# Recurrence gate pre-activations split over two PSUM banks per column half, with a marker increment after certain waits

A Trainium2 kernel in raw Bass, reviewed for correctness before it was run.

## The reference

~~~python
import numpy as np
import jax
import jax.numpy as jnp
def _softmax(x, axis=-1):
    return jax.nn.softmax(x, axis=axis)
def _gelu(x):
    return jax.nn.gelu(x, approximate=True)
def _silu(x):
    return jax.nn.silu(x)
def _sigmoid(x):
    return jax.nn.sigmoid(x)
def _layernorm(x, axis=-1, eps=1e-05):
    m = jnp.mean(x, axis=axis, keepdims=True)
    v = jnp.var(x, axis=axis, keepdims=True)
    return (x - m) / jnp.sqrt(v + eps)
def _scatter_add(tgt, idx, src, axis=0):
    return tgt.at[idx].add(src)
def _segment_sum(src, seg, n):
    return jax.ops.segment_sum(src, seg, n)
kernel_name = 'mk_gnn_ffn_d1_gnn_r32_88c1e4'
def setup_inputs(seed: int=0):
    np.random.seed(seed)
    _w = jnp.asarray
    def _rec_inputs():
        import jax
        import jax.numpy as jnp
        _gk = jax.random.key(seed)
        x = -0.0002117 + 1 * jax.random.normal(jax.random.fold_in(_gk, 1), (3125, 256), jnp.float32)
        _s = jax.random.randint(jax.random.fold_in(_gk, 2), (25000,), 0, 3125, jnp.int32)
        _d = jax.random.randint(jax.random.fold_in(_gk, 3), (25000,), 0, 3125, jnp.int32)
        _loop = jnp.arange(3125, dtype=jnp.int32)
        src = jnp.concatenate([_s, _d, _loop])
        dst = jnp.concatenate([_d, _s, _loop])
        _o = jnp.argsort(dst, stable=True)
        src = src[_o]
        dst = dst[_o]
        return (x, src, dst)
    x, src, dst = _rec_inputs()
    def _L0_gnn_setup():
        import jax, jax.numpy as jnp
        import numpy as np
        N_NODES = 3125
        N_EDGES = 100000
        IN_CH = 256
        OUT_CH = 256
        key = jax.random.key(seed)
        k1, k2, k3, k4, k5 = jax.random.split(key, 5)
        x = jax.random.normal(k1, (N_NODES, IN_CH), dtype=jnp.float32)
        src = jax.random.randint(k2, (N_EDGES,), 0, N_NODES, dtype=jnp.int64)
        dst = jax.random.randint(k3, (N_EDGES,), 0, N_NODES, dtype=jnp.int64)
        bound = 1.0 / np.sqrt(IN_CH)
        weight = jax.random.uniform(k4, (IN_CH, OUT_CH), minval=-bound, maxval=bound, dtype=jnp.float32)
        bias = jax.random.uniform(k5, (OUT_CH,), minval=-bound, maxval=bound, dtype=jnp.float32)
        return {'x': x, 'src': src, 'dst': dst, 'weight': weight, 'bias': bias}
    _L0_gnn_all = _L0_gnn_setup()
    _L0_gnn_in = {k: v for k, v in _L0_gnn_all.items() if k in ('weight', 'bias')}
    del _L0_gnn_all
    def _L0_ffn_setup():
        import jax, jax.numpy as jnp
        import numpy as np
        from jax import lax
        key = jax.random.key(seed)
        B, T, I, H = (64, 64, 256, 256)
        ks = jax.random.split(key, 13)
        s = 1.0 / np.sqrt(H)
        def w(k, shape):
            return jax.random.uniform(k, shape, jnp.float32, -s, s)
        return {'x': jax.random.normal(ks[0], (B, T, I), jnp.float32), 'U_i': w(ks[1], (I, H)), 'V_i': w(ks[2], (H, H)), 'b_i': w(ks[3], (H,)), 'U_f': w(ks[4], (I, H)), 'V_f': w(ks[5], (H, H)), 'b_f': w(ks[6], (H,)), 'U_c': w(ks[7], (I, H)), 'V_c': w(ks[8], (H, H)), 'b_c': w(ks[9], (H,)), 'U_o': w(ks[10], (I, H)), 'V_o': w(ks[11], (H, H)), 'b_o': w(ks[12], (H,))}
    _L0_ffn_all = _L0_ffn_setup()
    _L0_ffn_in = {k: v for k, v in _L0_ffn_all.items() if k in ('U_i', 'V_i', 'b_i', 'U_f', 'V_f', 'b_f', 'U_c', 'V_c', 'b_c', 'U_o', 'V_o', 'b_o')}
    del _L0_ffn_all
    return {'x': x, 'src': src, 'dst': dst, 'L0_gnn_weight': _L0_gnn_in['weight'], 'L0_gnn_bias': _L0_gnn_in['bias'], 'L0_ffn_U_i': _L0_ffn_in['U_i'], 'L0_ffn_V_i': _L0_ffn_in['V_i'], 'L0_ffn_b_i': _L0_ffn_in['b_i'], 'L0_ffn_U_f': _L0_ffn_in['U_f'], 'L0_ffn_V_f': _L0_ffn_in['V_f'], 'L0_ffn_b_f': _L0_ffn_in['b_f'], 'L0_ffn_U_c': _L0_ffn_in['U_c'], 'L0_ffn_V_c': _L0_ffn_in['V_c'], 'L0_ffn_b_c': _L0_ffn_in['b_c'], 'L0_ffn_U_o': _L0_ffn_in['U_o'], 'L0_ffn_V_o': _L0_ffn_in['V_o'], 'L0_ffn_b_o': _L0_ffn_in['b_o']}
def reference(x, src, dst, L0_gnn_weight, L0_gnn_bias, L0_ffn_U_i, L0_ffn_V_i, L0_ffn_b_i, L0_ffn_U_f, L0_ffn_V_f, L0_ffn_b_f, L0_ffn_U_c, L0_ffn_V_c, L0_ffn_b_c, L0_ffn_U_o, L0_ffn_V_o, L0_ffn_b_o):
    import jax
    import jax.numpy as jnp
    def _L0_gnn_ref(x, src, dst, weight, bias):
        import jax, jax.numpy as jnp
        import numpy as np
        N_NODES = 3125
        N_EDGES = 100000
        IN_CH = 256
        OUT_CH = 256
        h = jnp.matmul(x, weight) + bias
        agg = jax.ops.segment_sum(h[src], dst, num_segments=N_NODES)
        deg = jax.ops.segment_sum(jnp.ones((src.shape[0],), dtype=h.dtype), dst, num_segments=N_NODES)
        deg = jnp.maximum(deg, 1.0)[:, None]
        return agg / deg
    def _L0_ffn_ref(x, U_i, V_i, b_i, U_f, V_f, b_f, U_c, V_c, b_c, U_o, V_o, b_o):
        import jax, jax.numpy as jnp
        import numpy as np
        from jax import lax
        B, T, _ = x.shape
        H = U_i.shape[1]
        xt = jnp.swapaxes(x, 0, 1)
        xi = xt @ U_i + b_i
        xf = xt @ U_f + b_f
        xg = xt @ U_c + b_c
        xo = xt @ U_o + b_o
        h0 = jnp.zeros((B, H), x.dtype)
        c0 = jnp.zeros((B, H), x.dtype)
        def step(carry, xs):
            h, c = carry
            xi_t, xf_t, xg_t, xo_t = xs
            i_t = jax.nn.sigmoid(xi_t + h @ V_i)
            f_t = jax.nn.sigmoid(xf_t + h @ V_f)
            g_t = jnp.tanh(xg_t + h @ V_c)
            o_t = jax.nn.sigmoid(xo_t + h @ V_o)
            c_new = h * c + i_t * g_t
            h_new = o_t * jnp.tanh(c_new)
            return ((h_new, c_new), h_new)
        (_, _), hs = lax.scan(step, (h0, c0), (xi, xf, xg, xo))
        return jnp.swapaxes(hs, 0, 1)
    x = x + _L0_gnn_ref(_layernorm(x, axis=-1), src, dst, L0_gnn_weight, L0_gnn_bias)
    x = x + _L0_ffn_ref(_layernorm(x, axis=-1)[None], L0_ffn_U_i, L0_ffn_V_i, L0_ffn_b_i, L0_ffn_U_f, L0_ffn_V_f, L0_ffn_b_f, L0_ffn_U_c, L0_ffn_V_c, L0_ffn_b_c, L0_ffn_U_o, L0_ffn_V_o, L0_ffn_b_o)[0]
    return x
_drawn_inputs = setup_inputs
def setup_inputs(seed=0):
    import zlib
    import numpy as np
    out = dict(_drawn_inputs(seed))
    spreads = {}
    factors = {'L0_ffn_V_i': 8.0,
     'L0_ffn_b_i': 22.853,
     'L0_ffn_V_c': 3.851,
     'L0_ffn_b_c': 7.032,
     'L0_ffn_V_o': 8.0,
     'L0_ffn_b_o': 8.0}
    for name, (base, spread) in spreads.items():
        noise = np.random.default_rng([zlib.crc32(name.encode()), seed]).standard_normal(out[name].shape)
        drawn = base * np.exp(spread * noise) if base else spread * noise
        out[name] = jnp.asarray(drawn.astype(out[name].dtype))
    for name, factor in factors.items():
        out[name] = (out[name] * factor).astype(out[name].dtype)
    return out
~~~

## The kernel before

This version failed with a data race:

~~~text
PsumBankConflict: PSUM bank conflict (core 0): DVE READ(ps_g0) and the earlier PE WRITE(ps_g0) both use PSUM bank 6, partitions 0-31, and nothing orders them: the earlier instruction is PE instruction #1469 and engine DVE is only synchronized with PE instructions through #1465. Two engines may not access one 2048-byte PSUM bank within the same 32-partition quadrant at the same time, reads included and whether or not their bytes overlap (here partitions 0-127 on PE and 0-127 on DVE): the bank is one single-ported RAM per partition and the hardware does not arbitrate. On trn2 the NEFF runs to completion and NRT reports TRAINIUM_NC_ERROR_TYPE_PSUM_COLLISION (NRT_EXEC_COMPLETED_WITH_ERR, code 1004), a colliding read can return corrupted data and a colliding Activation or DVE write is mostly dropped; measured for every pairing of a PE write, an Activation read or write and a DVE read or write in one block, clean across quadrants and across banks. Order the two with a semaphore wait, or put them on different banks. (neuron-cc's scheduler fences such pairs, in a pass concourse does not run; Tile serializes the accesses to each PSUM bank.)
Prior Instruction I-1224 :  PE Matmult out=[dt.float32@ps_g0_set+315:[[512, 128], [1, 63]]] in=[dt.float32@agg_set:R[PE_tmp_1212][[9567, 128], [1, 63]], dt.float32@V_sb_set+1408:[[1536, 128], [1, 128]]] start_tensor_calc=False stop_tensor_calc=True tile_size=(128, 128) tile_position=(0, 0)  update:S[o_ps0]++1
[cut]
~~~

~~~python
from contextlib import ExitStack
import concourse.bass as bass
from concourse import mybir
F32 = mybir.dt.float32
I32 = mybir.dt.int32
U32 = mybir.dt.uint32
ALU = mybir.AluOpType
ACT = mybir.ActivationFunctionType
AX_X = mybir.AxisListType.X
P = 128
EPS = 1e-5
GROUP_TILES = 4
WIN = 64
STEPS = 25
WARM_FROM = 10
STATE_TOL = 2.0 ** -20
def kernel_body(nc, x, src, dst, w_gnn, b_gnn, U_i, V_i, b_i, U_c, V_c, b_c, U_o, V_o, b_o, out):
    N, D = x.shape
    E = src.shape[0]
    H = U_i.shape[1]
    DH = D // P
    HH = H // P
    CHUNKS = N // STEPS
    GROUP = GROUP_TILES * P
    GROUPS = -(-E // GROUP)
    TAIL = E - (GROUPS - 1) * GROUP
    TAIL_P, TAIL_J = divmod(TAIL, GROUP_TILES)
    PASSES = -(-N // WIN)
    PAIRS = GROUPS // 2
    MT = 3 * HH
    BLOCK = 4
    COLS = [(0, (CHUNKS + 1) // 2), ((CHUNKS + 1) // 2, CHUNKS)]
    assert N == CHUNKS * STEPS and D == DH * P and H == HH * P and D == H and CHUNKS <= P and GROUPS <= P and GROUPS % 2 == 0
    z_dram = nc.dram_tensor("z_dram", (N, D), F32, kind="Internal").ap()
    win_dram = nc.dram_tensor("win_dram", (GROUPS, 2), F32, kind="Internal").ap()
    with ExitStack() as ctx:
        def sb(name, shape, dt=F32):
            return ctx.enter_context(nc.sbuf_tensor(name, shape, dt))
        def ps(name, shape, dt=F32):
            return ctx.enter_context(nc.psum_tensor(name, shape, dt))
        def sem(name):
            return ctx.enter_context(nc.semaphore(name))
        x_sb = sb("x_sb", [CHUNKS, STEPS, D])
        gx = sb("gx", [P, STEPS, MT, CHUNKS])
        z_sb = gx[0:CHUNKS, :, :, :].rearrange("p s m k -> p (s m k)")[:, 0:STEPS * D].rearrange(
            "p (s d) -> p s d", s=STEPS)
        agg = sb("agg", [P, DH + 1, N + WIN])
        SLOT = HH * CHUNKS
        h_all = agg[:, :, :].rearrange("p a n -> p (a n)")[:, 0:(STEPS + 1) * SLOT].rearrange(
            "p (s m k) -> p s m k", s=STEPS + 1, m=HH)
        c_all = sb("c_all", [P, STEPS + 1, HH, CHUNKS])
        c_flat = c_all[:, :, :, :].rearrange("p s m k -> p (s m k)")
        Z2T = 2 * DH * BLOCK * CHUNKS
        z2T = c_flat[:, 0:Z2T].rearrange("p (b d s k) -> p b d s k", b=2, d=DH, s=BLOCK)
        dst_rows = c_flat[0:GROUPS, Z2T:Z2T + GROUP].bitcast(I32)
        dst_rows_f = c_flat[0:GROUPS, Z2T + GROUP:Z2T + 2 * GROUP]
        onehot = c_flat[:, Z2T + 3 * GROUP:Z2T + 3 * GROUP + 2 * GROUP_TILES * WIN].rearrange(
            "p (b j n) -> p b j n", b=2, j=GROUP_TILES)
        inv = c_flat[:, Z2T + 4 * GROUP:Z2T + 4 * GROUP + N // 5]
        rows = sb("rows", [P, 2, GROUP_TILES, D])
        src_sb = sb("src_sb", [P, GROUPS, GROUP_TILES], I32)
        src_now = sb("src_now", [P, 2, GROUP_TILES], I32)
        dst_sb = sb("dst_sb", [P, GROUPS, GROUP_TILES], I32)
        rel = sb("rel", [P, GROUPS, GROUP_TILES])
        base_bc = sb("base_bc", [P, GROUPS])
        win = sb("win", [GROUPS, 2])
        win_max = sb("win_max", [GROUPS, 1])
        win_row = sb("win_row", [1, GROUPS, 2])
        base_i = sb("base_i", [1, GROUPS], I32)
        wide_f = sb("wide_f", [1, 1])
        wide_i = sb("wide_i", [1, 1], I32)
        iota = sb("iota", [P, WIN])
        ones = sb("ones", [P, P])
        ident = sb("ident", [P, P])
        w_sb = sb("w_sb", [P, DH, D])
        b_sb = sb("b_sb", [1, D])
        U_sb = sb("U_sb", [P, DH, 3, H])
        V_sb = sb("V_sb", [P, HH, 3, H])
        gb = sb("gb", [P, 3, HH])
        stats = sb("stats", [CHUNKS, STEPS, 6])
        mv = sb("mv", [CHUNKS, STEPS, 2])
        rstd = sb("rstd", [CHUNKS, STEPS])
        var_eps = sb("var_eps", [CHUNKS, STEPS])
        sd = sb("sd", [CHUNKS, STEPS])
        newton = sb("newton", [CHUNKS, STEPS])
        z2 = sb("z2", [CHUNKS, 2, D])
        pre = sb("pre", [P, 2, MT, COLS[0][1]])
        gate = sb("gate", [P, 2, MT, COLS[0][1]])
        ig = sb("ig", [P, 2, HH, COLS[0][1]])
        hc = sb("hc", [P, 2, HH, COLS[0][1]])
        tc = sb("tc", [P, 2, HH, COLS[0][1]])
        gap = U_sb[:, :, :, :].rearrange("p d n h -> p (d n h)")[:, 0:2 * HH * (CHUNKS - 1)].rearrange(
            "p (a m k) -> p a m k", a=2, m=HH)
        near = sb("near", [P, 1])
        far_f = sb("far_f", [1, 1])
        far_i = sb("far_i", [1, 1], I32)
        ps_agg = [ps(f"ps_agg{i}", [P, 512]) for i in range(2)]
        ps_x = [ps(f"ps_x{i}", [P, 512]) for i in range(2)]
        ps_t = [ps(f"ps_t{i}", [P, 512]) for i in range(2)]
        ps_g = [ps(f"ps_g{i}", [P, 512]) for i in range(2)]
        x_in = sem("x_in")
        edges_set = sem("edges_set")
        src_in = sem("src_in")
        dst_in = sem("dst_in")
        dst_rows_in = sem("dst_rows_in")
        weights_in = sem("weights_in")
        ident_zero = sem("ident_zero")
        consts = sem("consts")
        dve_seq = sem("dve_seq")
        z_ready = sem("z_ready")
        z_out = sem("z_out")
        win_ready = sem("win_ready")
        win_out = sem("win_out")
        base_in = sem("base_in")
        wide_ready = sem("wide_ready")
        rows_in = [sem(f"rows_in{i}") for i in range(2 * GROUP_TILES)]
        src_copied = sem("src_copied")
        rows_used = sem("rows_used")
        onehot_ready = sem("onehot_ready")
        agg_added = sem("agg_added")
        mean_ready = sem("mean_ready")
        weights_scaled = sem("weights_scaled")
        msg_ready = sem("msg_ready")
        z2_ready = sem("z2_ready")
        z2T_ps = sem("z2T_ps")
        z2T_ready = sem("z2T_ready")
        gx_ps = sem("gx_ps")
        gx_ready = sem("gx_ready")
        start_set = sem("start_set")
        start_ready = sem("start_ready")
        moved = sem("moved")
        x1_ready = sem("x1_ready")
        var_ready = sem("var_ready")
        sqrt_ready = sem("sqrt_ready")
        ig_ps = [sem(f"ig_ps{i}") for i in range(2)]
        o_ps = [sem(f"o_ps{i}") for i in range(2)]
        ig_pre = [sem(f"ig_pre{i}") for i in range(2)]
        o_pre = [sem(f"o_pre{i}") for i in range(2)]
        ig_gate = [sem(f"ig_gate{i}") for i in range(2)]
        o_gate = [sem(f"o_gate{i}") for i in range(2)]
        hc_ready = [sem(f"hc_ready{i}") for i in range(2)]
        ig_ready = [sem(f"ig_ready{i}") for i in range(2)]
        c_ready = [sem(f"c_ready{i}") for i in range(2)]
        tc_ready = [sem(f"tc_ready{i}") for i in range(2)]
        h_ready = [sem(f"h_ready{i}") for i in range(2)]
        near_ready = sem("near_ready")
        near_ps = sem("near_ps")
        far_ready = sem("far_ready")
        hT_ready = sem("hT_ready")
        out_ready = sem("out_ready")
        out_done = sem("out_done")
        WARM = STEPS - WARM_FROM
        ROUNDS = [(WARM_FROM, 0), (0, WARM), (0, WARM + STEPS)]
        DONE = WARM + 2 * STEPS
        N_WEIGHTS = 16 * 11
        block = ctx.enter_context(nc.Block())
        @block.sync
        def _(sp):
            x_rows = x.rearrange("(k s) d -> k s d", s=STEPS)
            sp.dma_start(x_sb[:, :, :], x_rows).then_inc(x_in, 16)
            sp.dma_start(dst_rows[0:GROUPS - 1, :], dst[0:(GROUPS - 1) * GROUP].rearrange("(g e) -> g e", e=GROUP)
                         ).then_inc(dst_rows_in, 16)
            sp.dma_start(dst_rows[GROUPS - 1:GROUPS, 0:TAIL], dst[E - TAIL:E].rearrange("(a e) -> a e", a=1)
                         ).then_inc(dst_rows_in, 16)
            sp.dma_start(dst_rows[GROUPS - 1:GROUPS, TAIL:GROUP],
                         dst[E - (GROUP - TAIL):E].rearrange("(a e) -> a e", a=1)).then_inc(dst_rows_in, 16)
            sp.wait_ge(edges_set, 2)
            for t_sb, t, s in ((dst_sb, dst, dst_in), (src_sb, src, src_in)):
                sp.dma_start(t_sb[:, 0:GROUPS - 1, :],
                             t[0:(GROUPS - 1) * GROUP].rearrange("(g p j) -> p g j", p=P, j=GROUP_TILES)
                             ).then_inc(s, 16)
                sp.dma_start(t_sb[0:TAIL_P, GROUPS - 1, :],
                             t[(GROUPS - 1) * GROUP:E - TAIL_J].rearrange("(p j) -> p j", j=GROUP_TILES)
                             ).then_inc(s, 16)
                sp.dma_start(t_sb[TAIL_P:TAIL_P + 1, GROUPS - 1, 0:TAIL_J],
                             t[E - TAIL_J:E].rearrange("(a j) -> a j", a=1)).then_inc(s, 16)
            sp.wait_ge(win_ready, 1)
            sp.dma_start(win_dram, win[:, :]).then_inc(win_out, 16)
            sp.wait_ge(win_out, 16)
            sp.dma_start(win_row[0:1, :, :], win_dram.rearrange("(a g) c -> a g c", a=1)).then_inc(base_in, 16)
            with nc.allow_non_contiguous_dma("window starts"):
                sp.dma_start(base_bc[:, :], win_dram[:, 0].partition_broadcast(P)).then_inc(base_in, 16)
            sp.wait_ge(z_ready, STEPS)
            sp.dma_start(z_dram.rearrange("(k s) d -> k s d", s=STEPS), z_sb).then_inc(z_out, 16)
            out_rows = out.rearrange("(k s) d -> k s d", s=STEPS)
            for b in range(0, STEPS, 5):
                sp.wait_ge(out_ready, b + 5)
                sp.dma_start(out_rows[:, b:b + 5, :], x_sb[:, b:b + 5, :]).then_inc(out_done, 16)
            sp.wait_ge(out_done, 16 * (STEPS // 5))
        def at_each_round(eng, run_round, count_near=None):
            for n, (first, done) in enumerate(ROUNDS):
                run_round(first, done, n + 1)
            if count_near:
                count_near()
            eng.wait_ge(far_ready, 1)
            far = eng.value_load(far_i[0:1, 0:1], min_val=0, max_val=1)
            with eng.If(far > 0):
                with eng.Fori(0, CHUNKS) as r:
                    run_round(0, r * STEPS + DONE, r + (len(ROUNDS) + 1))
        @block.gpsimd
        def _(pool):
            nc.gpsimd.memset(src_sb[:, :, :], 0).then_inc(edges_set, 1)
            nc.gpsimd.memset(dst_sb[:, :, :], -1).then_inc(edges_set, 1)
            nc.gpsimd.iota(iota[:, :], pattern=[[1, WIN]], base=0, channel_multiplier=0,
                           allow_small_or_imprecise_dtypes=True).then_inc(consts, 1)
            nc.gpsimd.memset(ones[:, :], 1.0).then_inc(consts, 1)
            nc.gpsimd.memset(ident[:, :], 0.0).then_inc(ident_zero, 1)
            pool.wait_ge(ident_zero, 1)
            nc.gpsimd.affine_select(out=ident[:, :], in_=ident[:, :], compare_op=ALU.not_equal, fill=1.0, base=0,
                                    pattern=[[-1, P]], channel_multiplier=1).then_inc(consts, 1)
            src_cols = src_sb[:, :, :].rearrange("p g j -> p (g j)")
            def gather(i, b, turn):
                if turn is not None:
                    pool.wait_ge(rows_used, 2 * turn + (b - 1))
                nc.gpsimd.tensor_copy(src_now[:, b, :], src_cols[:, bass.ds((2 * i + b) * GROUP_TILES, GROUP_TILES)]
                                      ).then_inc(src_copied, 1)
                pool.wait_ge(src_copied, 2 * (0 if turn is None else turn) + (b + 1))
                for j in range(GROUP_TILES):
                    pool.indirect_dma_start(
                        rows[:, b, j, :], None, z_dram,
                        bass.IndirectOffsetOnAxis(ap=src_now[:, b, j:j + 1].bitcast(U32), axis=0),
                    ).then_inc(rows_in[b * GROUP_TILES + j], 16)
            pool.wait_ge(src_in, 48)
            pool.wait_ge(z_out, 16)
            for b in range(2):
                gather(0, b, None)
            with pool.Fori(1, PAIRS) as i:
                for b in range(2):
                    gather(i, b, i)
            pool.wait_ge(wide_ready, 1)
            wide = pool.value_load(wide_i[0:1, 0:1], min_val=0, max_val=1)
            with pool.If(wide > 0):
                with pool.Fori(1, PASSES) as n:
                    with pool.Fori(0, PAIRS) as i:
                        for b in range(2):
                            gather(i, b, n * PAIRS + i)
            def run_round(first, done, starts):
                pool.wait_ge(start_ready, starts)
                with pool.Fori(first, STEPS) as s:
                    turn = s + (done - first)
                    for q, (c0, c1) in enumerate(COLS):
                        pool.wait_ge(h_ready[q], turn)
                        nc.gpsimd.tensor_tensor(hc[:, q, :, 0:c1 - c0], h_all[:, bass.ds(s, 1), :, c0:c1],
                                                c_all[:, bass.ds(s, 1), :, c0:c1], ALU.mult).then_inc(hc_ready[q], 1)
            at_each_round(pool, run_round)
        @block.scalar
        def _(act):
            for n, (U, V, b) in enumerate(((U_i, V_i, b_i), (U_c, V_c, b_c), (U_o, V_o, b_o))):
                act.dma_start(U_sb[:, :, n, :], U.rearrange("(a p) h -> p a h", p=P)).then_inc(weights_in, 16)
                act.dma_start(V_sb[:, :, n, :], V.rearrange("(a p) h -> p a h", p=P)).then_inc(weights_in, 16)
                with nc.allow_non_contiguous_dma("bias columns"):
                    act.dma_start(gb[:, n, :], b.rearrange("(a p) -> p a", p=P)).then_inc(weights_in, 16)
            act.dma_start(w_sb[:, :, :], w_gnn.rearrange("(a p) h -> p a h", p=P)).then_inc(weights_in, 16)
            act.dma_start(b_sb[:, :], b_gnn.rearrange("(a h) -> a h", a=1)).then_inc(weights_in, 16)
            def deviation(n, s0, s1):
                act.wait_ge(var_ready, n)
                nc.scalar.activation(sd[:, s0:s1], var_eps[:, s0:s1], ACT.Sqrt).then_inc(sqrt_ready, 1)
            deviation(1, 0, STEPS)
            act.wait_ge(weights_scaled, 7)
            tile = 0
            deviation(2, 0, BLOCK)
            for b0 in range(0, STEPS, BLOCK):
                nb = min(BLOCK, STEPS - b0)
                if b0 + nb < STEPS:
                    deviation(b0 // BLOCK + 3, b0 + nb, min(b0 + nb + BLOCK, STEPS))
                for m in range(MT):
                    act.wait_ge(gx_ps, tile + 1)
                    nc.scalar.activation(gx[:, b0:b0 + nb, m, :],
                                         ps_x[tile % 2][:, 0:nb * CHUNKS].rearrange("p (s k) -> p s k", s=nb),
                                         ACT.Identity, bias=gb[:, m // HH, m % HH:m % HH + 1]).then_inc(gx_ready, 1)
                    tile += 1
            def run_round(first, done, starts):
                with act.Fori(first, STEPS) as s:
                    turn = s + (done - first)
                    for q, (c0, c1) in enumerate(COLS):
                        n = c1 - c0
                        act.wait_ge(ig_pre[q], turn + 1)
                        nc.scalar.activation(gate[:, q, 0:2 * HH, 0:n], pre[:, q, 0:2 * HH, 0:n], ACT.Tanh
                                             ).then_inc(ig_gate[q], 1)
                        act.wait_ge(o_pre[q], turn + 1)
                        nc.scalar.activation(gate[:, q, 2 * HH:MT, 0:n], pre[:, q, 2 * HH:MT, 0:n], ACT.Tanh
                                             ).then_inc(o_gate[q], 1)
                        act.wait_ge(c_ready[q], turn + 1)
                        nc.scalar.activation(tc[:, q, :, 0:n], c_all[:, bass.ds(s + 1, 1), :, c0:c1], ACT.Tanh,
                                             scale=0.5).then_inc(tc_ready[q], 1)
            at_each_round(act, run_round)
        @block.tensor
        def _(pe):
            pe.wait_ge(consts, 3)
            def sum_edges(b, turn):
                for j in range(GROUP_TILES):
                    pe.wait_ge(rows_in[b * GROUP_TILES + j], 16 * turn + 16)
                pe.wait_ge(onehot_ready, 2 * turn + (b + 1))
                for d in range(DH + 1):
                    for j in range(GROUP_TILES):
                        lhs = rows[:, b, j, d * P:(d + 1) * P] if d < DH else ones[:, :]
                        mm = nc.tensor.matmul(ps_agg[b][:, d * WIN:(d + 1) * WIN], lhs, onehot[:, b, j, :],
                                              start=(j == 0), stop=(j == GROUP_TILES - 1))
                mm.then_inc(rows_used, 1)
            for b in range(2):
                sum_edges(b, 0)
            with pe.Fori(1, PAIRS) as i:
                for b in range(2):
                    pe.wait_ge(agg_added, 2 * i + (b - 1))
                    sum_edges(b, i)
            pe.wait_ge(wide_ready, 1)
            wide = pe.value_load(wide_i[0:1, 0:1], min_val=0, max_val=1)
            with pe.If(wide > 0):
                with pe.Fori(1, PASSES) as n:
                    with pe.Fori(0, PAIRS) as i:
                        for b in range(2):
                            turn = n * PAIRS + i
                            pe.wait_ge(agg_added, 2 * turn + (b - 1))
                            sum_edges(b, turn)
            pe.wait_ge(mean_ready, 1)
            pe.wait_ge(weights_scaled, 7)
            def message(s):
                if s >= 2:
                    pe.wait_ge(x1_ready, s - 1)
                for d in range(DH):
                    nc.tensor.matmul(ps_agg[s % 2][0:CHUNKS, 0:D], agg[:, d, s:N:STEPS], w_sb[:, d, :],
                                     start=(d == 0), stop=False)
                nc.tensor.matmul(ps_agg[s % 2][0:CHUNKS, 0:D], agg[0:1, DH, s:N:STEPS], b_sb[0:1, :],
                                 start=False, stop=True).then_inc(msg_ready, 1)
            def turn_z2(s):
                pe.wait_ge(z2_ready, s + 1)
                if s >= 2:
                    pe.wait_ge(z2T_ready, s - 1)
                for d in range(DH):
                    mm = nc.tensor.transpose(ps_t[s % 2][:, d * CHUNKS:(d + 1) * CHUNKS],
                                             z2[:, s % 2, d * P:(d + 1) * P], ident[0:CHUNKS, 0:CHUNKS])
                mm.then_inc(z2T_ps, 1)
            tile = 0
            def gates_x(b0):
                nonlocal tile
                nb = min(BLOCK, STEPS - b0)
                pe.wait_ge(z2T_ready, b0 + nb)
                for m in range(MT):
                    if tile >= 2:
                        pe.wait_ge(gx_ready, tile - 1)
                    for d in range(DH):
                        mm = nc.tensor.matmul(ps_x[tile % 2][:, 0:nb * CHUNKS],
                                              U_sb[:, d, m // HH, (m % HH) * P:(m % HH + 1) * P],
                                              z2T[:, (b0 // BLOCK) % 2, d, 0:nb, :].rearrange("p s k -> p (s k)"),
                                              start=(d == 0), stop=(d == DH - 1))
                    mm.then_inc(gx_ps, 1)
                    tile += 1
            for b0 in range(0, STEPS, BLOCK):
                for s in range(b0, min(b0 + BLOCK, STEPS)):
                    message(s)
                if b0 > 0:
                    gates_x(b0 - BLOCK)
                for s in range(b0, min(b0 + BLOCK, STEPS)):
                    turn_z2(s)
            gates_x((STEPS - 1) // BLOCK * BLOCK)
            def run_round(first, done, starts):
                pe.wait_ge(start_ready, starts)
                with pe.Fori(first, STEPS) as s:
                    turn = s + (done - first)
                    for q, (c0, c1) in enumerate(COLS):
                        pe.wait_ge(h_ready[q], turn)
                        for m in range(MT):
                            for d in range(HH):
                                mm = nc.tensor.matmul(ps_g[q][:, m * (c1 - c0):(m + 1) * (c1 - c0)],
                                                      V_sb[:, d, m // HH, (m % HH) * P:(m % HH + 1) * P],
                                                      h_all[:, bass.ds(s, 1), d, c0:c1],
                                                      start=(d == 0), stop=(d == HH - 1))
                            if m == 2 * HH - 1:
                                mm.then_inc(ig_ps[q], 1)
                        mm.then_inc(o_ps[q], 1)
            def count_near():
                pe.wait_ge(near_ready, 1)
                nc.tensor.matmul(ps_t[0][0:1, 0:1], near[:, :], ones[:, 0:1], start=True, stop=True
                                 ).then_inc(near_ps, 1)
            at_each_round(pe, run_round, count_near)
            for s in range(STEPS):
                if s >= 2:
                    pe.wait_ge(out_ready, s - 1)
                for d in range(HH):
                    mm = nc.tensor.transpose(ps_t[s % 2][0:CHUNKS, d * P:(d + 1) * P], h_all[:, s + 1, d, :],
                                             ident[:, :])
                mm.then_inc(hT_ready, 1)
        @block.vector
        def _(dve):
            seq = [0]
            def link(ins):
                seq[0] += 1
                ins.then_inc(dve_seq, 1)
                dve.wait_ge(dve_seq, seq[0])
            def norm_stats(s, t):
                link(nc.vector.bn_stats(stats[:, s, :], t))
                nc.vector.bn_aggr(mv[:, s, :], stats[:, s, :]).then_inc(dve_seq, 1)
                seq[0] += 1
            sqrts = [0]
            def inverse_deviation(s0, s1):
                ve, y, t = var_eps[:, s0:s1], rstd[:, s0:s1], newton[:, s0:s1]
                nc.vector.tensor_scalar(ve, mv[:, s0:s1, 1], EPS, None, ALU.add).then_inc(var_ready, 1)
                sqrts[0] += 1
                dve.wait_ge(sqrt_ready, sqrts[0])
                link(nc.vector.reciprocal(y, sd[:, s0:s1]))
                link(nc.vector.tensor_tensor(t, y, y, ALU.mult))
                link(nc.vector.tensor_tensor(t, t, ve, ALU.mult))
                link(nc.vector.tensor_scalar(t, t, -0.5, 1.5, ALU.mult, ALU.add))
                link(nc.vector.tensor_tensor(y, y, t, ALU.mult))
            dve.wait_ge(x_in, 16)
            for s in range(STEPS):
                norm_stats(s, x_sb[:, s, :])
            dve.wait_ge(dve_seq, seq[0])
            inverse_deviation(0, STEPS)
            for s in range(STEPS):
                nc.vector.tensor_scalar(z_sb[:, s, :], x_sb[:, s, :], mv[:, s, 0:1], rstd[:, s:s + 1],
                                        ALU.subtract, ALU.mult).then_inc(z_ready, 1)
            dve.wait_ge(dst_rows_in, 48)
            link(nc.vector.tensor_copy(dst_rows_f[:, :], dst_rows[:, :]))
            link(nc.vector.tensor_reduce(win[:, 0:1], dst_rows_f[:, :], AX_X, ALU.min))
            link(nc.vector.tensor_reduce(win_max[:, :], dst_rows_f[:, :], AX_X, ALU.max))
            link(nc.vector.tensor_tensor(win_max[:, :], win_max[:, :], win[:, 0:1], ALU.subtract))
            nc.vector.tensor_scalar(win[:, 1:2], win_max[:, :], float(WIN), None, ALU.is_ge).then_inc(win_ready, 1)
            nc.vector.memset(agg[:, :, :], 0.0).then_inc(dve_seq, 1)
            seq[0] += 1
            dve.wait_ge(dve_seq, seq[0])
            dve.wait_ge(base_in, 32)
            link(nc.vector.tensor_reduce(wide_f[:, :], win_row[0:1, :, 1], AX_X, ALU.max))
            nc.vector.tensor_copy(wide_i[:, :], wide_f[:, :]).then_inc(wide_ready, 1)
            link(nc.vector.tensor_copy(base_i[:, :], win_row[0:1, :, 0]))
            dve.wait_ge(dst_in, 48)
            link(nc.vector.tensor_tensor(rel[:, :, :], dst_sb[:, :, :],
                                         base_bc[:, :].unsqueeze(2).to_broadcast([P, GROUPS, GROUP_TILES]),
                                         ALU.subtract))
            dve.wait_ge(consts, 1)
            def targets(i, b):
                nc.vector.tensor_tensor(
                    onehot[:, b, :, :], iota[:, :].unsqueeze(1).to_broadcast([P, GROUP_TILES, WIN]),
                    rel[:, bass.ds(2 * i + b, 1), :].rearrange("p a j -> p (a j)").unsqueeze(2).to_broadcast(
                        [P, GROUP_TILES, WIN]),
                    ALU.is_equal).then_inc(onehot_ready, 1)
            def add_sums(i, b, turn):
                base = dve.value_load(base_i[0:1, bass.ds(2 * i + b, 1)], min_val=0, max_val=N)
                dve.wait_ge(rows_used, 2 * turn + (b + 1))
                nc.vector.tensor_tensor(agg[:, :, bass.ds(base, WIN)], agg[:, :, bass.ds(base, WIN)],
                                        ps_agg[b][:, 0:(DH + 1) * WIN].rearrange("p (d n) -> p d n", n=WIN),
                                        ALU.add).then_inc(agg_added, 1)
                dve.wait_ge(agg_added, 2 * turn + (b + 1))
            for b in range(2):
                targets(0, b)
            with dve.Fori(1, PAIRS) as i:
                for b in range(2):
                    add_sums(i - 1, b, i - 1)
                    targets(i, b)
            for b in range(2):
                add_sums(PAIRS - 1, b, PAIRS - 1)
            wide = dve.value_load(wide_i[0:1, 0:1], min_val=0, max_val=1)
            with dve.If(wide > 0):
                with dve.Fori(1, PASSES) as n:
                    nc.vector.tensor_scalar(rel[:, :, :], rel[:, :, :], -float(WIN), None, ALU.add
                                            ).then_inc(moved, 1)
                    nc.vector.tensor_scalar(base_i[:, :], base_i[:, :], WIN, N, ALU.add, ALU.min
                                            ).then_inc(moved, 1)
                    dve.wait_ge(moved, 2 * n)
                    with dve.Fori(0, PAIRS) as i:
                        for b in range(2):
                            targets(i, b)
                            add_sums(i, b, n * PAIRS + i)
            for n0 in range(0, N, N // 5):
                nn = slice(n0, n0 + N // 5)
                link(nc.vector.tensor_scalar(inv[:, :], agg[:, DH, nn], 1.0, None, ALU.max))
                link(nc.vector.reciprocal(inv[:, :], inv[:, :]))
                link(nc.vector.tensor_tensor(agg[:, 0:DH, nn], agg[:, 0:DH, nn],
                                             inv[:, :].unsqueeze(1).to_broadcast([P, DH, N // 5]), ALU.mult))
            nc.vector.tensor_scalar(agg[:, DH, 0:N], agg[:, DH, 0:N], 1.0, None, ALU.min).then_inc(mean_ready, 1)
            dve.wait_ge(weights_in, N_WEIGHTS)
            for n, half in ((0, 0.5), (2, 0.5)):
                nc.vector.tensor_scalar(U_sb[:, :, n, :], U_sb[:, :, n, :], half, None, ALU.mult
                                        ).then_inc(weights_scaled, 1)
                nc.vector.tensor_scalar(gb[:, n, :], gb[:, n, :], half, None, ALU.mult).then_inc(weights_scaled, 1)
                nc.vector.tensor_scalar(V_sb[:, :, n, :], V_sb[:, :, n, :], half * 0.5, None, ALU.mult
                                        ).then_inc(weights_scaled, 1)
            nc.vector.tensor_scalar(V_sb[:, :, 1, :], V_sb[:, :, 1, :], 0.5, None, ALU.mult).then_inc(weights_scaled, 1)
            for b0 in range(0, STEPS, BLOCK):
                b1 = min(b0 + BLOCK, STEPS)
                for s in range(b0, b1):
                    dve.wait_ge(msg_ready, s + 1)
                    nc.vector.tensor_tensor(x_sb[:, s, :], x_sb[:, s, :], ps_agg[s % 2][0:CHUNKS, 0:D], ALU.add
                                            ).then_inc(x1_ready, 1)
                    dve.wait_ge(x1_ready, s + 1)
                    norm_stats(s, x_sb[:, s, :])
                dve.wait_ge(dve_seq, seq[0])
                inverse_deviation(b0, b1)
                for s in range(b0, b1):
                    if s >= 2:
                        dve.wait_ge(z2T_ps, s - 1)
                    nc.vector.tensor_scalar(z2[:, s % 2, :], x_sb[:, s, :], mv[:, s, 0:1], rstd[:, s:s + 1],
                                            ALU.subtract, ALU.mult).then_inc(z2_ready, 1)
                    for t in ([s - 1] if s > b0 else []) + ([s] if s == b1 - 1 else []):
                        dve.wait_ge(z2T_ps, t + 1)
                        if t >= 2 * BLOCK and t % BLOCK == 0:
                            dve.wait_ge(gx_ps, MT * (t // BLOCK - 1))
                        nc.vector.tensor_copy(z2T[:, (t // BLOCK) % 2, :, t % BLOCK, :],
                                              ps_t[t % 2][:, 0:DH * CHUNKS].rearrange("p (d k) -> p d k", d=DH)
                                              ).then_inc(z2T_ready, 1)
            dve.wait_ge(gx_ready, MT * -(-STEPS // BLOCK))
            nc.vector.memset(c_all[:, WARM_FROM, :, :], 0.0).then_inc(start_set, 1)
            nc.vector.memset(h_all[:, 0, :, 0:1], 0.0).then_inc(start_set, 1)
            nc.vector.memset(c_all[:, 0, :, 0:1], 0.0).then_inc(start_set, 1)
            nc.vector.memset(h_all[:, WARM_FROM, :, :], 0.0).then_inc(start_set, 1)
            dve.wait_ge(start_set, 4)
            nc.vector.memset(far_f[:, :], 0.0).then_inc(start_ready, 1)
            def run_round(first, done, starts):
                if first == 0:
                    for q in range(2):
                        dve.wait_ge(h_ready[q], done)
                    nc.vector.tensor_copy(h_all[:, 0, :, 1:CHUNKS], h_all[:, STEPS, :, 0:CHUNKS - 1]
                                          ).then_inc(start_set, 1)
                    nc.vector.tensor_copy(c_all[:, 0, :, 1:CHUNKS], c_all[:, STEPS, :, 0:CHUNKS - 1]
                                          ).then_inc(start_ready, 1)
                    dve.wait_ge(start_ready, starts)
                with dve.Fori(first, STEPS) as s:
                    turn = s + (done - first)
                    for q, (c0, c1) in enumerate(COLS):
                        n = c1 - c0
                        v_part = ps_g[q][:, 0:MT * n].rearrange("p (m k) -> p m k", m=MT)
                        now = bass.ds(s, 1)
                        then = bass.ds(s + 1, 1)
                        dve.wait_ge(ig_ps[q], turn + 1)
                        nc.vector.tensor_tensor(pre[:, q, 0:2 * HH, 0:n], v_part[:, 0:2 * HH, :],
                                                gx[:, now, 0:2 * HH, c0:c1], ALU.add).then_inc(ig_pre[q], 1)
                        dve.wait_ge(o_ps[q], turn + 1)
                        nc.vector.tensor_tensor(pre[:, q, 2 * HH:MT, 0:n], v_part[:, 2 * HH:MT, :],
                                                gx[:, now, 2 * HH:MT, c0:c1], ALU.add).then_inc(o_pre[q], 1)
                        dve.wait_ge(ig_gate[q], turn + 1)
                        nc.vector.scalar_tensor_tensor(out=ig[:, q, :, 0:n], in0=gate[:, q, 0:HH, 0:n], scalar=1.0,
                                                       in1=gate[:, q, HH:2 * HH, 0:n], op0=ALU.add, op1=ALU.mult
                                                       ).then_inc(ig_ready[q], 1)
                        dve.wait_ge(ig_ready[q], turn + 1)
                        dve.wait_ge(hc_ready[q], turn + 1)
                        nc.vector.scalar_tensor_tensor(out=c_all[:, then, :, c0:c1], in0=hc[:, q, :, 0:n], scalar=0.5,
                                                       in1=ig[:, q, :, 0:n], op0=ALU.mult, op1=ALU.add
                                                       ).then_inc(c_ready[q], 1)
                        dve.wait_ge(tc_ready[q], turn + 1)
                        nc.vector.scalar_tensor_tensor(out=h_all[:, then, :, c0:c1], in0=gate[:, q, 2 * HH:MT, 0:n],
                                                       scalar=1.0, in1=tc[:, q, :, 0:n], op0=ALU.add, op1=ALU.mult
                                                       ).then_inc(h_ready[q], 1)
            def count_near():
                for q in range(2):
                    dve.wait_ge(h_ready[q], DONE)
                for n, state in enumerate((h_all, c_all)):
                    link(nc.vector.tensor_tensor(gap[:, n, :, :], state[:, STEPS, :, 0:CHUNKS - 1],
                                                 state[:, 0, :, 1:CHUNKS], ALU.subtract))
                link(nc.vector.tensor_tensor(gap, gap, gap, ALU.mult))
                link(nc.vector.tensor_scalar(gap, gap, STATE_TOL ** 2, None, ALU.is_le))
                nc.vector.tensor_reduce(near[:, :], gap.rearrange("p a m k -> p (a m k)"), AX_X, ALU.add
                                        ).then_inc(near_ready, 1)
                dve.wait_ge(near_ps, 1)
                link(nc.vector.tensor_scalar(far_f[:, :], ps_t[0][0:1, 0:1], float(P * 2 * HH * (CHUNKS - 1)), None,
                                             ALU.is_lt))
                nc.vector.tensor_copy(far_i[:, :], far_f[:, :]).then_inc(far_ready, 1)
            at_each_round(dve, run_round, count_near)
            for s in range(STEPS):
                dve.wait_ge(hT_ready, s + 1)
                nc.vector.scalar_tensor_tensor(out=x_sb[:, s, :], in0=ps_t[s % 2][0:CHUNKS, 0:H], scalar=0.5,
                                               in1=x_sb[:, s, :], op0=ALU.mult, op1=ALU.add).then_inc(out_ready, 1)
_INS = ['x', 'src', 'dst', 'L0_gnn_weight', 'L0_gnn_bias', 'L0_ffn_U_i', 'L0_ffn_V_i', 'L0_ffn_b_i',
        'L0_ffn_U_c', 'L0_ffn_V_c', 'L0_ffn_b_c', 'L0_ffn_U_o', 'L0_ffn_V_o', 'L0_ffn_b_o']
def kernel(**inputs):
    import numpy as _np
    import concourse.bacc as _bacc
    from concourse import mybir as _mybir
    from concourse.bass_utils import run_bass_kernel_spmd as _run
    nc = _bacc.Bacc("TRN2", target_bir_lowering=False, num_devices=1)
    arrays, args = {}, []
    for name in _INS:
        a = _np.ascontiguousarray(inputs[name])
        arrays[f"in_{name}_dram"] = a
        args.append(nc.dram_tensor(f"in_{name}_dram", a.shape, _mybir.dt.from_np(a.dtype), kind="ExternalInput").ap())
    args.append(nc.dram_tensor("out_0_dram", inputs["x"].shape, _mybir.dt.float32, kind="ExternalOutput").ap())
    kernel_body(nc, *args)
    r = _run(nc, [arrays], core_ids=[0])
    return r.results[0]["out_0_dram"]
~~~

## The change

In the chunked recurrence, the input and cell gate products of each column half stay in `ps_g[q]`, while the output gate product moves to `ps_x[q]`, which is idle once the input projections are done. VectorE can then add the first four gate tiles while TensorE is still producing the last two, with the two engines on different banks. A new semaphore `waits_passed` is incremented right after waits that a loop or a DMA follows, so that each such wait is followed by an instruction of its own engine.

~~~diff
--- before.py
+++ after.py
@@ -142,8 +142,9 @@
         ig_ready = [sem(f"ig_ready{i}") for i in range(2)]
         c_ready = [sem(f"c_ready{i}") for i in range(2)]
         tc_ready = [sem(f"tc_ready{i}") for i in range(2)]
         h_ready = [sem(f"h_ready{i}") for i in range(2)]
+        waits_passed = sem("waits_passed")
         near_ready = sem("near_ready")
         near_ps = sem("near_ps")
         far_ready = sem("far_ready")
         hT_ready = sem("hT_ready")
@@ -214,8 +215,9 @@
                     pool.wait_ge(rows_used, 2 * turn + (b - 1))
                 nc.gpsimd.tensor_copy(src_now[:, b, :], src_cols[:, bass.ds((2 * i + b) * GROUP_TILES, GROUP_TILES)]
                                       ).then_inc(src_copied, 1)
                 pool.wait_ge(src_copied, 2 * (0 if turn is None else turn) + (b + 1))
+                pool.sem_inc(waits_passed)
                 for j in range(GROUP_TILES):
                     pool.indirect_dma_start(
                         rows[:, b, j, :], None, z_dram,
                         bass.IndirectOffsetOnAxis(ap=src_now[:, b, j:j + 1].bitcast(U32), axis=0),
@@ -235,8 +237,9 @@
                         for b in range(2):
                             gather(i, b, n * PAIRS + i)
             def run_round(first, done, starts):
                 pool.wait_ge(start_ready, starts)
+                pool.sem_inc(waits_passed)
                 with pool.Fori(first, STEPS) as s:
                     turn = s + (done - first)
                     for q, (c0, c1) in enumerate(COLS):
                         pool.wait_ge(h_ready[q], turn)
@@ -354,15 +357,17 @@
                     turn_z2(s)
             gates_x((STEPS - 1) // BLOCK * BLOCK)
             def run_round(first, done, starts):
                 pe.wait_ge(start_ready, starts)
+                pe.sem_inc(waits_passed)
                 with pe.Fori(first, STEPS) as s:
                     turn = s + (done - first)
                     for q, (c0, c1) in enumerate(COLS):
                         pe.wait_ge(h_ready[q], turn)
                         for m in range(MT):
                             for d in range(HH):
-                                mm = nc.tensor.matmul(ps_g[q][:, m * (c1 - c0):(m + 1) * (c1 - c0)],
+                                bank, at = (ps_g[q], m) if m < 2 * HH else (ps_x[q], m - 2 * HH)
+                                mm = nc.tensor.matmul(bank[:, at * (c1 - c0):(at + 1) * (c1 - c0)],
                                                       V_sb[:, d, m // HH, (m % HH) * P:(m % HH + 1) * P],
                                                       h_all[:, bass.ds(s, 1), d, c0:c1],
                                                       start=(d == 0), stop=(d == HH - 1))
                             if m == 2 * HH - 1:
@@ -456,8 +461,9 @@
                                             ).then_inc(moved, 1)
                     nc.vector.tensor_scalar(base_i[:, :], base_i[:, :], WIN, N, ALU.add, ALU.min
                                             ).then_inc(moved, 1)
                     dve.wait_ge(moved, 2 * n)
+                    dve.sem_inc(waits_passed)
                     with dve.Fori(0, PAIRS) as i:
                         for b in range(2):
                             targets(i, b)
                             add_sums(i, b, n * PAIRS + i)
@@ -513,20 +519,22 @@
                                           ).then_inc(start_set, 1)
                     nc.vector.tensor_copy(c_all[:, 0, :, 1:CHUNKS], c_all[:, STEPS, :, 0:CHUNKS - 1]
                                           ).then_inc(start_ready, 1)
                     dve.wait_ge(start_ready, starts)
+                    dve.sem_inc(waits_passed)
                 with dve.Fori(first, STEPS) as s:
                     turn = s + (done - first)
                     for q, (c0, c1) in enumerate(COLS):
                         n = c1 - c0
-                        v_part = ps_g[q][:, 0:MT * n].rearrange("p (m k) -> p m k", m=MT)
+                        v_ig = ps_g[q][:, 0:2 * HH * n].rearrange("p (m k) -> p m k", k=n)
+                        v_o = ps_x[q][:, 0:HH * n].rearrange("p (m k) -> p m k", k=n)
                         now = bass.ds(s, 1)
                         then = bass.ds(s + 1, 1)
                         dve.wait_ge(ig_ps[q], turn + 1)
-                        nc.vector.tensor_tensor(pre[:, q, 0:2 * HH, 0:n], v_part[:, 0:2 * HH, :],
+                        nc.vector.tensor_tensor(pre[:, q, 0:2 * HH, 0:n], v_ig,
                                                 gx[:, now, 0:2 * HH, c0:c1], ALU.add).then_inc(ig_pre[q], 1)
                         dve.wait_ge(o_ps[q], turn + 1)
-                        nc.vector.tensor_tensor(pre[:, q, 2 * HH:MT, 0:n], v_part[:, 2 * HH:MT, :],
+                        nc.vector.tensor_tensor(pre[:, q, 2 * HH:MT, 0:n], v_o,
                                                 gx[:, now, 2 * HH:MT, c0:c1], ALU.add).then_inc(o_pre[q], 1)
                         dve.wait_ge(ig_gate[q], turn + 1)
                         nc.vector.scalar_tensor_tensor(out=ig[:, q, :, 0:n], in0=gate[:, q, 0:HH, 0:n], scalar=1.0,
                                                        in1=gate[:, q, HH:2 * HH, 0:n], op0=ALU.add, op1=ALU.mult
~~~

## The check

The check is the build for the chip, then a run in the instruction-level simulator with its race detector on. The run must end, and the outputs must be finite and agree with the reference within bounds. The ways it can end:

A. it passes
B. a data race: two accesses to the same memory (SBUF, PSUM or DRAM) that nothing orders, a PSUM bank conflict among them
C. a semaphore race: a wait that different increments can meet, or an increment or clear that is not ordered with a wait and can change what the wait sees
D. deadlock or hang: instructions wait on each other for ever, whether the build finds the cycle, the simulator stops, or the run times out
E. NaN or inf turns up in an output or on the way
F. wrong values: finite, but they differ from the reference by more than the check allows
G. a read of memory that was never written or still holds another tile's data, or an access out of bounds
H. the build refuses the kernel: no space, an operand or instruction that the hardware rules do not allow, or a check of the builder such as low-precision accumulation
I. the chip stops the program with an error

## The review, before the run

**How far the earlier run got.** The old report names PE instruction #1469. Edge sums give 104 groups × 12 = 1248 matmuls, messages 75, z2 transposes 50 and input gates 7·6·2 = 84, which makes 1457. Twelve more are the first recurrence step of half 0. The graph part had therefore run under the detector with `wide` at 0. Rounds, `count_near` and output are still unproven.

**PSUM banks in a step.** The PSUM page of the Trainium skill says two engines must not touch one bank and quadrant at once, even at disjoint columns. That was the old fault. Now m = 0..3 go to `ps_g[q]` and m = 4, 5 to `ps_x[q]`.
- DVE reads `v_ig` after `ig_ps[q]`, which sits on the last matmul of m = 3. PE then writes only `ps_x[q]` or the other half's banks.
- DVE reads `v_o` after `o_ps[q]`.
- PE returns to either bank only after `pe.wait_ge(h_ready[q], turn)`. DVE raises that after both reads.
- ACT touches no PSUM in the recurrence.

**Reuse of `ps_x`.** ACT read tiles 40 and 41 from these banks. PE itself waited only for `gx_ready` ≥ 40. DVE waits for 6·7 = 42 before its memsets, and `far_f` then raises `start_ready`. PE waits for that, so the order holds transitively.

**Sizes.** Halves are 63 and 62 columns. `ps_g` uses at most 252 fp32 and `ps_x` 126, both under 512. The rearranges with `k=n` give [P,4,n] and [P,2,n], matching `pre` and `gx`. Accumulation groups follow one another, so clearing written-bits hurts no open sum.

**Counts.** Round 0 has turns 0..14, round 1 has 15..39 and round 2 has 40..64. `h_ready` stands at 15, 40 and 65 where `done` and `DONE` ask for it. `start_ready` is 1, 2, 3, and r+4 in the fallback.

**SBUF in a step, safe:**
- `pre` is rewritten after `tc_ready[q]`, and ACT's `pre` reads precede that increment.
- `gate` and `tc` are rewritten after `ig_pre[q]`, which follows DVE's last reads.
- `hc` is rewritten after `h_ready[q]`.
- DVE reads the output gate without waiting on `o_gate`, but the later `tc_ready` from in-order ACT covers it.
- The column shift into slot 0 precedes `start_ready`, for which PE and Pool wait.

**Aliases.** `h_all` over `agg`, `c_all` over `z2T` and `onehot`, and `gap` over `U_sb` are overwritten only after their PE readers finished.

**`waits_passed`.** Pool, PE and DVE increment it and nothing waits on it, so no wait can be met by the wrong increment and no engine can block on it. It brings the kernel to about 70 semaphores; the skill's overview lists 256. The remaining doubt is whether `sem_inc` with one argument builds.

**Convergence test and output.** PE writes `ps_t[0]` after `near_ready`. DVE reads it after `near_ps`, and PE reuses it after `far_ready`. The largest count, 128·496 = 63488, is exact in fp32. Output transposes alternate banks and wait for `out_ready` ≥ s−1.

**Initialisation.** Slot 10 is zeroed for every column before round 0. Slot 0 is zeroed for chunk 0 and copied for the rest, so no unwritten state is read.

**Numerics.** State is stored as 2h and 2c. `hc` is 4hc and halved, `ig` is 2ig, tanh uses scale 0.5, and V carries 0.25, 0.5, 0.25. The unused forget gate is rightly absent. Estimated contraction is about 0.6 per step, so the round 2 start, with 40 steps of history, is off by about 1e-9. A failed test only costs exact extra rounds.

**Least trusted.** The `start_ready` wait in PE's `run_round` carries both the new `ps_x` ordering and the shifted state. After it come the newly reached rounds and the `sem_inc` calls.

A 79%, B 7%, C 4%, D 2%, E 1%, F 3%, G 1%, H 3%, I 0%

Forecast: A

## The result

The version passed the check.

## Why

**The bank that failed before.** The earlier run decides where the fault was. PE issues 104·12 = 1248 matmuls for the edges, then 75, 50 and 84, which makes 1457. The first recurrence step of half 0 adds 12 and ends at #1469, the instruction the message names. Its eighth matmul, the last of m = 3, is #1465, up to which DVE was synchronized. So DVE had passed `dve.wait_ge(ig_ps[q], turn + 1)` and was reading `ps_g0` while nothing ordered it against m = 4 and 5 in that bank.

`bank, at = (ps_g[q], m) if m < 2 * HH else (ps_x[q], m - 2 * HH)` moves exactly those two tiles. Each PSUM tensor is [128, 512] fp32, one full bank. The message's bank 6 for `ps_g0` fits allocation in order, with six banks before it. Both reads are ordered: `v_ig` by `ig_ps[q]`, raised on the last write of that step to `ps_g[q]`, and `v_o` by `o_ps[q]`.

**The next step's writes.** PE writes either bank of half q again only after `pe.wait_ge(h_ready[q], turn)`. DVE raises `h_ready[q]` at the end of the half's step, behind `tc_ready[q]`, which follows both adds through ACT. One shared bank, say `ps_x[0]` for both halves, would have broken this. Half 1 waits only for `h_ready[1]`, so its output-gate matmuls could write while DVE still read half 0's `v_o`.

**The bank's earlier use.** ACT reads the last two input-projection tiles, 40 and 41, from `ps_x[0]` and `ps_x[1]`. `dve.wait_ge(gx_ready, MT * -(-STEPS // BLOCK))` asks for 6·7 = 42, so both reads are complete. The memsets follow, then `start_ready`, for which PE waits. A threshold of 40 would have matched PE's own last `gx_ready` wait and left both reads unordered against the new writes.

**Layout.** Half 0 has 63 columns and half 1 has 62. `k=n` splits 4n and 2n columns correctly. Keeping `at = m` for `ps_x` would have put the results at columns 4n to 6n, while `v_o` reads 0 to 2n.

**Rounds.** The turns are 0..14, 15..39 and 40..64. `h_ready` stands at 15, 40 and 65 where the next stage waits for it.

**`waits_passed`.** It is only incremented and has no wait, so it can neither satisfy nor block one.

**Not settled.** The bank split and the marker increments came in one change. No run with the split alone is shown, so whether the increments are needed is open. The old report shows only that the code without them reached the recurrence. Nothing printed shows whether the `far` fallback was entered, how close the outputs came to the bounds, or how much time the split saves.

## On a chip

No chip run is shown. The ScalarE page of the Trainium skill says Sqrt and Tanh are table approximations with error budgets; the chip's values, the margin of the `STATE_TOL` test and whether the extra rounds run there are not shown. That the bank order also holds on silicon rests on the semaphore waits in the code.

## The review in hindsight

The forecast was right. Two steps decided it. The review counted PE's matmuls to 1457 and matched #1469 to the first recurrence step. It then followed both banks through `ig_ps[q]`, `o_ps[q]` and `h_ready[q]`, and closed the new risk of borrowing `ps_x` with the wait for 42.

The same count also gives #1465 as the `ig_ps` matmul. The review did not use this, though it would have confirmed the exact unordered pair.

One step rests on a guess: "Estimated contraction is about 0.6 per step". No line or run gives that figure. The review limited the damage by noting that a failed test only leads to more rounds.

The doubt whether `sem_inc` with one argument builds is settled by the pass.

## What to carry to other kernels

When one engine should read early results while another is still producing later ones, put the two parts in different PSUM banks; the tool message shows that disjoint bytes in one bank are not enough. If the second bank is borrowed from an earlier phase, find that phase's last access to it by each other engine and follow the semaphore chain from each to the first new write, with the counts worked out. Give each interleaved half its own bank and check the wait before that bank is written again, or check that each half's wait also covers the other half's reads.
